# Gated cross-attention with per-head temperatures, followed by a quantized feed-forward block

A Trainium2 kernel in raw Bass, and a series of changes to it. Each change is traced through the code, then its result is given.

The kernel runs one timeline of slots, eight per batch row, and every engine walks the same slots with its own part of the work for several batches at once. TensorE forms queries, keys, values, output projections and back-transposes one after another in the shared PSUM buffer `p_m` (the keys of the first two batches in `p_t`), and scores in `p_s` and `p_t`; ScalarE takes the exponentials, VectorE does reductions and copies out of PSUM, and GpSimd splits operands into bf16 parts and prepares small constants. A small MLP whose products ride in spare columns of `p_o` yields a temperature per batch and head, whose doubled inverse is kept in the ring `ct`. The feed-forward weights are scaled, rounded and clipped during the first rows, and the row tiles of the feed-forward start among the attention's last slots. All order between engines comes from counted semaphores; `ORDER`, `emptied` and `take` decide when `p_m` may be reused.

## The inputs

The reference program's inputs, by name, type and shape:

~~~text
x: float32 [32, 112, 256]
ctx_1024: float32 [32, 375, 256]
g_xattn: float32 [1]
g_ffn: float32 [1]
L0_xattn_Wq: float32 [256, 256]
L0_xattn_bq: float32 [256]
L0_xattn_Wk: float32 [256, 256]
L0_xattn_bk: float32 [256]
L0_xattn_Wv: float32 [256, 256]
L0_xattn_bv: float32 [256]
L0_xattn_Wo: float32 [256, 256]
L0_xattn_bo: float32 [256]
L0_xattn_w1: float32 [64, 3]
L0_xattn_b1: float32 [64]
L0_xattn_w2: float32 [64, 64]
L0_xattn_b2: float32 [64]
L0_xattn_w3: float32 [1, 64]
L0_xattn_b3: float32 [1]
L0_ffn_w_gate: float32 [1024, 256]
L0_ffn_w_up: float32 [1024, 256]
L0_ffn_w_down: float32 [256, 1024]
~~~

## The kernel

This version passes the check below. Parts that the changes do not touch are left out, as marked.

~~~python
import math
from contextlib import ExitStack
import concourse.bass as bass
from concourse import mybir
F32 = mybir.dt.float32
BF16 = mybir.dt.bfloat16
ALU = mybir.AluOpType
ACT = mybir.ActivationFunctionType
AX = mybir.AxisListType
B, SQ, SK, D = 32, 112, 375, 256
H, DK = 16, 16
P = 128
C = D // P
HG = P // DK
KC = 3
KR = P
KEYS = [min(KR, SK - c * KR) for c in range(KC)]
SKP = KC * KR
VW = 32
F = 1024
FC = F // P
DH = 64
LOG_T_MIN, LOG_T_MAX = math.log(0.1), math.log(10.0)
EPS = 1e-5
ROUND = 1.5 * 2.0 ** 23
FLT_MAX = 3.4028234663852886e38
TWO_ONES = 1.0 + 0x3F80 / 2.0 ** 23
PARTS = 3
K_STACK = [0, 1, 2, 0, 1, 0]
STACK = len(K_STACK) * DK
MROW = STACK
SLOTS = 8
RING = 4
KRING = 6
CRING = 6
VRING = 3
SRING = 8
K_AHEAD = 2
Q_AHEAD = 2
V_LAG = 2
BACK = 26
O_LAG = 4
P_LAG = 5
LN_GROUPS = [(0, 1), (1, 4), (4, 10)]
HOMED = 4
LN2 = math.log(2.0)
TILES = B * SQ // P
GROUP = 2
EARLY_TILES = 22
EARLY_GROUPS = EARLY_TILES // GROUP
TAILED = EARLY_GROUPS + 1
HRING, XRING, T_LAG, Y_LAG, YRING = 4, 8, 2, 5, 4
ON_DVE = 7
XSC_MIN = 1e-5 * math.sqrt(EPS)
GROUPS = TILES // GROUP
TAIL = SLOTS * B + 2
def gated_block(nc, x_d, ctx_d, cst, out_d):
    qbounce = nc.dram_tensor("qbounce", (KRING, PARTS, DK * H, SQ), BF16).ap()
    x2_d = nc.dram_tensor("x2_dram", (B, SQ, D), F32).ap()
# ... lines 60 to 62 left out
    with es:
        def sb(name, shape, dt=F32):
            return es.enter_context(nc.sbuf_tensor(name, shape, dt))
        def ps(name, shape, dt=F32):
            return es.enter_context(nc.psum_tensor(name, shape, dt))
        def sem(name):
            return es.enter_context(nc.semaphore(name))
# ... lines 70 to 72 left out
        w1b = sb("w1b_sb", [P, 3, DH])
        w2t, w3b = sb("w2t_sb", [DH, DH]), sb("w3b_sb", [DH, P])
        b1, b2, b3 = sb("b1_sb", [DH, 1]), sb("b2_sb", [DH, 1]), sb("b3_sb", [P, 1])
        gx, tg = sb("gx_sb", [P, 1]), sb("tg_sb", [P, 1])
        ident, identb = sb("ident_sb", [P, P]), sb("identb_sb", [P, P], BF16)
        hmask = sb("hmask_sb", [P, HG])
        st1, mv = sb("st1", [SQ, B, 6]), sb("mv", [SQ, B, 2])
# ... lines 80 to 95 left out
        fa, fb, fc, fd, fe = (sb(f"f{i}", [SQ, 2 * H]) for i in "abcde")
        prod, prodm = sb("prod", [P, 2, C]), sb("prodm", [P, 2, HG, C])
        hid1, hid2 = sb("hid1", [DH, 2 * H]), sb("hid2", [DH, 2 * H])
        ltc = sb("ltc", [P, 2 * H])
        b3c, t_lo, t_hi = sb("b3c", [P, 1]), sb("t_lo", [P, 1]), sb("t_hi", [P, 1])
        ct = sb("ct", [P, RING, H])
        pt = sb("pt", [P, 8, KC, SQ])
        oa = sb("oa", [P, H // 4, SQ])
# ... lines 104 to 107 left out
        LN_REST = LN_GROUPS[-1][1]
        PAIRS = (B - LN_REST) // 2
        x_in_pt = pt[0:SQ, :, :, :].rearrange("s a c q -> s (a c q)")
        passing = [x2[:, :, :], xt[0:SQ, :, :], xm[:, :, :]]
        def x_row(b):
            return x_in_pt[:, b * D:(b + 1) * D]
        FW = D * F // P
# ... lines 115 to 132 left out
        def roomy(ring, elements, bf16=False):
            first = room_at[0]
            each = elements // 2 if bf16 else elements
            room_at[0] = first + ring * each
            view = room.ap().bitcast(BF16) if bf16 else room.ap()
            scale = 2 if bf16 else 1
            return [view[:, scale * (first + i * each):scale * (first + (i + 1) * each)] for i in range(ring)]
# ... lines 140 to 142 left out
        def in_half(h):
            return slice(h * FW // 2, (h + 1) * FW // 2)
        def halves(n):
            return [slice(0, F // 2), slice(F // 2, F)] if n == TILES - 1 else [slice(0, F)]
        def need(k):
            return (P * k + P - 1) // SQ
        def xqt(k):
            slot = k % (GROUP * TAILED)
            home, at = (in_kp, slot) if slot < 17 else (in_kf, slot - 17) if slot < EARLY_TILES else (in_ctx, slot - EARLY_TILES)
            return home[:, at * D:(at + 1) * D].rearrange("p (c r) -> p c r", c=C)
# ... lines 153 to 156 left out
        RIDE, RIDE_H, RIDE_G = SK, H // 4 * SQ, H // 4 * SQ + 2 * H
# ... lines 158 to 160 left out
        t_h1 = p_o[0:DH, RIDE_H:RIDE_H + 2 * H]
        t_h2 = p_o[0:DH, RIDE_G:RIDE_G + 2 * H]
        t_h3 = p_o[:, RIDE_H:RIDE_H + 2 * H]
        OT_AT = 2
        V_AT = {6: (0, V_LAG), 7: (1, V_LAG), 0: (2, V_LAG + 1)}
        V_COPY_AT = {7: (0, V_LAG), 0: (1, V_LAG + 1), 1: (2, V_LAG + 1)}
        last_ride = p_t[1][:, 0:C * SQ].rearrange("p (c q) -> p c q", c=C)
# ... lines 168 to 171 left out
        def st_home(r, i):
            return p_s[1][:, i, :] if r + BACK >= TAIL and r % 2 == 1 else p_t[i][:, :]
        def ride_of(t, m5):
            return last_ride if m5 == B - 1 else tail_ride if t >= TAIL else ride[t % 2]
        def p_xq(i):
            home = p_s[0].ap().bitcast(BF16).rearrange("p b k -> p (b k)") if i < EARLY_GROUPS else p_t[1].ap().bitcast(BF16)
            return home[:, 0:GROUP * D].rearrange("p (g c r) -> p g c r", g=GROUP, c=C)
# ... lines 179 to 197 left out
        s_s, s_max, s_e1, s_bn = sem("s_scores"), sem("s_max"), sem("s_exp1"), sem("s_bn")
        s_mp, s_mpx, s_mt, s_mtc, s_mrow = sem("s_m_split"), sem("s_m_chain"), sem("s_m_transposed"), sem("s_m_copied"), sem("s_m_rows")
        s_feat, s_fx, s_fr = sem("s_feats"), sem("s_feat_chain"), sem("s_feat_recip")
        s_h1, s_g1, s_h2, s_g2, s_h3, s_ltc, s_c = (sem(f"s_mlp_{i}") for i in ("h1", "g1", "h2", "g2", "h3", "logt_clipped", "c"))
        s_st, s_e2, s_pv, s_oc = sem("s_scores_t"), sem("s_exp2"), sem("s_pv"), sem("s_o_copied")
        s_ob, s_rl, s_on, s_onx, s_ong = (sem(f"s_o_{i}") for i in ("back", "recip", "normed", "guard_chain", "guarded"))
        s_ott, s_otc, s_op, s_xb, s_x2 = sem("s_ot"), sem("s_ot_copied"), sem("s_o_projected"), sem("s_xb"), sem("s_x2")
# ... lines 205 to 218 left out
        s_xr = [sem(f"s_f_residual{i}") for i in range(XRING)]
        s_out = [sem(f"s_f_out{i}") for i in range(YRING)]
        WEIGHTS = 11
        PRP_ONES, PRP_ROWS, PRP_VA = 1, 3, 3 + VRING
        WQ, IDB, TGBO, W1B, B3 = 2, 3, 1, 4, 7
        WRAW_AT, ABS_AT, TOT_AT, VA_AT = (6, 1, 3), ((13, 14), (9, 10), (11, 12)), 15, (20, 25, 26)
        SCALE_AT, UNCLIPPED_AT, CLIP_ROWS = ((17, 19), (16, 17), (20, 21)), ((25, 26), (18, 19), (24, 24)), 6
        PAIR_AT, PAIR_BN, PAIR_AGGR, ROWS_AT = 2, 10, 11, 9
        TN_TOT, TN_SCALE, TN_TGD = 2, 3, 4
        LN_DONE = 4 * len(LN_GROUPS)
        LN_VPE, LN_ALL = LN_DONE + 1, LN_DONE + 2
        LN_AT, LN_SQRT_AT, LN_RSTD_AT = (None, -16, -6), (None, -13, -4), (None, None, -4)
        FIRST_STACK, X2_AT = -10, -8
        REST_VAR, REST_SQRT, REST_RSTD = 6 * SLOTS + 6, 6 * SLOTS + 7, 7 * SLOTS + 1
        def ln_group(x):
            return next(i for i, (first, end) in enumerate(LN_GROUPS) if first <= x < end)
        def pair_at(t, lag):
            j, off = divmod(t - PAIR_AT - lag, 3)
            return j if off == 0 and 0 <= j < PAIRS else None
        def count(per_batch, n, extra=0):
            return per_batch * n + extra
        def ring_count(per_use, n, ring):
            return per_use * (n // ring + 1)
        ORDER = ["V2", "Q", "K0", "OP", "K1", "OB", "V0", "V1"]
        OF = {"Q": Q_AHEAD, "V0": -V_LAG, "V1": -V_LAG, "V2": -V_LAG - 1, "OP": -P_LAG, "K0": K_AHEAD, "K1": K_AHEAD, "OB": -O_LAG}
        FIRST, FIRST_KEYS = 2, {-16: (0, 0), -14: (0, 1), -12: (1, 0), -10: (1, 1)}
        def k_home(f, c):
            return p_t[c] if f < FIRST else p_m
        def active(piece, n):
            return 0 <= n + OF[piece] < B
        def emptied(piece, n):
            b = n + OF[piece]
            return {
                "Q": (s_qc, count(1, b, 1)),
                "V0": (s_vc, count(3, b, 1)), "V1": (s_vc, count(3, b, 2)), "V2": (s_vc, count(3, b, 3)),
                "K0": (s_kc, count(2, b, 1)), "K1": (s_kc, count(2, b, 2)),
                "OB": (s_on, count(1, b, 1)), "OP": (s_x2, count(1, b, 1)),
            }[piece]
# ... lines 257 to 265 left out
        def exps_done(t, i):
            return 2 * t + i + 1
        def pair_of(n):
            return n % 2 == 0 and 2 <= n <= B
        def roomy_row(n):
            return pair_of(n) and n < B
        def queries_at(n):
            return 0 if roomy_row(n - 1) else 1
        def turned(t):
            n, p = divmod(t, SLOTS)
            x = n + 1 + Q_AHEAD if p == 7 and pair_of(n) else n + Q_AHEAD if p == 0 and not pair_of(n - 1) else B
            return x if 0 <= x < B else None
        BETWEEN = {SLOTS * (B + 3) + 4: 0, SLOTS * (B + 3) + 6: 1, SLOTS * (B + 3) + 7: 2, SLOTS * (B + 4) + 1: 3, SLOTS * (B + 4) + 2: 4, SLOTS * (B + 4) + 5: 5, SLOTS * (B + 5) + 4: 6, SLOTS * (B + 6) + 4: 7}
        X_AT, SQ_AT = TAIL, 9
        VAR_AT, SQRT_AT, RSTD_AT, RSTD_LATE = SLOTS * B + 6, SLOTS * B + 7, SLOTS * (B + 3) + 2, 18
        IDLE = {TILES: 2, TILES + 3: 1}
        LATE_AT = {10: TAILED, 13: TAILED + 1}
        def stat_slot(b):
            n = b + P_LAG + 2
            return SLOTS * n + 5 if n > B - 2 else SLOTS * (n + n % 2) + 7
        def stat_load_slot(b):
            return SLOTS * (b + P_LAG + 1) + 6 if b + P_LAG + 2 > B - 2 else SLOTS * (b + P_LAG + 2)
        def group_at(t, lag):
            i, odd = divmod(t - X_AT - lag, 2)
            return i if odd == 0 and 0 <= i < TAILED else None
        def timeline(slot, tile):
            for t in range(-SLOTS * K_AHEAD, SLOTS * (B + P_LAG + 1) + 7):
                slot(t)
                if t in BETWEEN:
                    tile(BETWEEN[t])
            for s in range(len(BETWEEN), TILES + Y_LAG + 3):
                tile(s)
        block = es.enter_context(nc.Block())
        @block.sync
        def _(sp):
            def load_ctx(b):
                sp.dma_start(ctxt[:, b % CRING], ctx_d[b].rearrange("(c p) k -> p c k", p=P)).then_inc(s_ctx[b % CRING], 16)
            def load_xa(b):
                sp.dma_start(xa[:, b % 2, :], x_d[b]).then_inc(s_xa[b % 2], 16)
            def load_w(dst, name, done):
                sp.dma_start(dst[:, :, :], cst[name].rearrange("(c p) o -> p c o", p=P)).then_inc(done, 16)
            def load_x(i):
                first, end = LN_GROUPS[i]
                sp.dma_start(x_in_pt[:, first * D:end * D].rearrange("s (b d) -> s b d", d=D), x_d[first:end].rearrange("b s d -> s b d")).then_inc(s_xs[i], 16)
# ... lines 310 to 316 left out
            def load_pair(j):
                if j >= len(passing):
                    sp.wait_ge(s_pbn, count(1, j - len(passing), 1))
                b = LN_REST + 2 * j
                sp.dma_start(passing[j % len(passing)], x_d[b:b + 2].rearrange("b s d -> s b d")).then_inc(s_xp[j % len(passing)], 16)
            def stack_first():
                for i, part in sorted(enumerate(K_STACK), key=lambda s: s[1]):
                    if i == part:
                        sp.wait_ge(*((s_kx, 1), (s_kx, 3), (s_kp2, 1))[part])
                    if i == 1:
                        bounce_q(0)
                    dst = kst[0][i * DK:(i + 1) * DK].rearrange("d (h c) k -> d h c k", c=C)[:, :, 0, 0:SK]
                    sp.dma_start(dst, kp[:, 0, 0, part, :]).then_inc(s_kst[0], 16)
            def stack_k(f, c):
                sp.wait_ge(s_kp2, count(2, f, c + 1))
                for i, part in enumerate(K_STACK):
                    dst = kst[f % KRING][i * DK:(i + 1) * DK].rearrange("d (h c) k -> d h c k", c=C)[:, :, c, 0:SK]
                    sp.dma_start(dst, kp[:, f % 2, c, part, :]).then_inc(s_kst[f % KRING], 16)
            def bounce_q(f):
                sp.wait_ge(s_qp2, count(1, f, 1))
                sp.dma_start(qbounce[f % KRING].rearrange("r (p c) q -> p r (c q)", c=C),
                             qp[:, f % 2].rearrange("p r c q -> p r (c q)")).then_inc(s_qd, 16)
            def load_group(i):
                if i >= 2:
                    sp.wait_ge(s_gx, count(4, i - 2, 1))
                for g in range(GROUP):
                    k = GROUP * i + g
                    sp.dma_start(xl[:, i % 2, g, :], x2_rows[P * k:P * (k + 1)]).then_inc(s_gl[i % 2], 16)
            def slot(t):
# ... lines 346 to 352 left out
                    b = n - 1
                    sp.wait_ge(s_mtc, count(1, b, 1))
                    sp.dma_start(qst[b % KRING][MROW:MROW + PARTS], nmt[:, :]).then_inc(s_mrow, 16)
                if p == 4 and 0 < f < B:
                    bounce_q(f)
                if p == 5 and HOMED <= n + 4 < B:
                    sp.wait_ge(s_xn, count(1, n + 4 - 2, 1))
                    load_xa(n + 4)
                if p == 5 and 0 <= n - 4 < B:
                    m = n - 4
                    if m >= 2:
                        sp.wait_ge(s_x2, count(1, m - 2, 1))
                    else:
                        sp.wait_ge(s_pbn, PAIRS - 2)
                    sp.dma_start(xm[:, m % 2, :], x_d[m]).then_inc(s_xm[m % 2], 16)
                if p == 5 and 0 <= n - P_LAG < B:
                    m5 = n - P_LAG
                    sp.wait_ge(s_x2, count(1, m5, 1))
                    sp.dma_start(x2_d[m5], x2[:, m5 % 2, :]).then_inc(s_x2d[m5 % 2], 16)
                if t == FIRST_STACK:
                    stack_first()
# ... lines 374 to 376 left out
                    stack_k(f, 0)
                if p == 0 and 0 < n + 1 < B:
                    stack_k(n + 1, 1)
                if p == 7 and 0 <= f < B:
                    sp.wait_ge(s_qd, count(16, f, 16))
                    for row, first in ((0, 0), (3, 1), (5, 2)):
                        src = qbounce[f % KRING][first:PARTS].rearrange("r (d h) q -> (r d) (h q)", d=DK)
                        dst = qst[f % KRING][row * DK:(row + PARTS - first) * DK].rearrange("p h q -> p (h q)")
                        sp.dma_start(dst, src).then_inc(s_qst[f % KRING], 16)
                j = pair_at(t, 0)
                if j is not None:
                    load_pair(j)
                if 1 <= t - ROWS_AT + 1 < KRING:
                    if t == ROWS_AT:
                        sp.wait_ge(s_prp, PRP_ROWS)
                    sp.dma_start(kst[t - ROWS_AT + 1][MROW:MROW + PARTS], kst[0][MROW:MROW + PARTS]).then_inc(s_ones, 16)
                for k in range(TILES):
# ... lines 394 to 431 left out
        def _(pool):
            nc.gpsimd.memset(ones, 1.0).then_inc(s_prp, 1)
            pool.wait_ge(s_prp, PRP_ONES)
            nc.gpsimd.memset(stacks[0:MROW + PARTS, :, :, SK:SKP].rearrange("p i h k -> p (i h) k"), 0.0).then_inc(s_prp, 1)
            pool.wait_ge(s_prp, PRP_ONES + 1)
            nc.gpsimd.memset(room[MROW:MROW + PARTS, 0:H * SKP // 2], TWO_ONES).then_inc(s_prp, 1)
            pool.wait_ge(s_prp, PRP_ROWS)
            def split_k(b, c):
                pool.wait_ge(s_kc, count(2, b, c + 1))
                if b == 1 and c == 0:
                    pool.wait_ge(s_kp2, 2)
                if b >= 2:
                    pool.wait_ge(s_kst[(b - 2) % KRING], ring_count(192, b - 2, KRING))
                hi, mid, lo = (kp[:, b % 2, c, i] for i in range(PARTS))
                done = count(6, b, 3 * c) if b == 0 else count(6, b, 3 * c - 3)
                nc.gpsimd.tensor_scalar(hi, kf[:, c], 1.0, 0.0, ALU.mult, ALU.add).then_inc(s_kx, 1)
                pool.wait_ge(s_kx, done + 1)
                nc.gpsimd.tensor_tensor(kf[:, c], kf[:, c], hi, ALU.subtract).then_inc(s_kx, 1)
                pool.wait_ge(s_kx, done + 2)
                nc.gpsimd.tensor_scalar(mid, kf[:, c], 1.0, 0.0, ALU.mult, ALU.add).then_inc(s_kx, 1)
                pool.wait_ge(s_kx, done + 3)
                nc.gpsimd.tensor_tensor(lo, kf[:, c], mid, ALU.subtract).then_inc(s_kp2, 1)
# ... lines 454 to 468 left out
            def slot(t):
# ... lines 470 to 481 left out
                    nc.gpsimd.tensor_scalar(nmp[:, 1], nmr[:, :], 1.0, 0.0, ALU.mult, ALU.add).then_inc(s_mpx, 1)
                    pool.wait_ge(s_mpx, count(3, b, 3))
                    nc.gpsimd.tensor_tensor(nmp[:, 2], nmr[:, :], nmp[:, 1], ALU.subtract).then_inc(s_mp, 1)
                if p == 6 and 0 < n + K_AHEAD < B:
                    split_k(n + K_AHEAD, 1)
                if p == 1 and 0 <= m5 < B:
                    if m5 == 0:
                        pool.wait_ge(s_smallw, TGBO)
                    else:
                        pool.wait_ge(s_x2, count(1, m5))
                    pool.wait_ge(s_xm[m5 % 2], ring_count(16, m5, 2))
                    nc.gpsimd.tensor_tensor(xm[:, m5 % 2, :], xm[:, m5 % 2, :], bo[0:SQ, :], ALU.add).then_inc(s_xb, 1)
                if p == 3 and 0 < n + Q_AHEAD < B:
                    split_q(n + Q_AHEAD)
                if p == 2 and pair_of(n):
# ... lines 497 to 499 left out
                    def upto(i):
                        pool.wait_ge(s_fx, 9 * (j - 1) + i)
# ... lines 502 to 504 left out
                    else:
                        pool.wait_ge(s_h1, j - 1)
                    nc.gpsimd.tensor_scalar(fe[:, :], me, even / odd, 0.0, ALU.mult, ALU.add).then_inc(s_fx, 1)
                    nc.gpsimd.tensor_tensor(fb[:, :], me, mo, ALU.subtract).then_inc(s_fx, 1)
# ... lines 509 to 537 left out
                if p == 7 and 0 <= m < B:
                    pool.wait_ge(s_on, count(1, m, 1))
                    nc.gpsimd.tensor_scalar(onn[:, :], on[:, :], 0.0, -FLT_MAX, ALU.min, ALU.max).then_inc(s_onx, 1)
                    nc.gpsimd.tensor_scalar(on[:, :], on[:, :], FLT_MAX, 0.0, ALU.min, ALU.max).then_inc(s_onx, 1)
                    if m > 0:
                        pool.wait_ge(s_ott, count(1, m))
                    pool.wait_ge(s_onx, count(2, m, 2))
                    nc.gpsimd.tensor_tensor(ong[:, :], onn[:, :], on[:, :], ALU.add).then_inc(s_ong, 1)
                if t == 13:
                    pool.wait_ge(s_w, 16 * WEIGHTS)
                    pool.wait_ge(s_pra, 1)
                    nc.gpsimd.tensor_scalar(bo[:, :], bo[:, :], tg[:, 0:1], 0.0, ALU.mult, ALU.add).then_inc(s_smallw, 1)
                    for j, s in enumerate((1.0 / (SQ * SK), -1.0 / SQ, 1.0 / (SQ * (SK - 1.0) * (SK // 2) ** 2))):
                        nc.gpsimd.tensor_scalar(w1b[:, j], w1b[:, j], s, 0.0, ALU.mult, ALU.add).then_inc(s_smallw, 1)
                    for dst, s in ((b3c, LN2), (t_lo, LOG_T_MIN), (t_hi, LOG_T_MAX)):
                        nc.gpsimd.tensor_scalar(dst[:, :], b3[:, :], -1.0, s, ALU.mult, ALU.add).then_inc(s_smallw, 1)
                for h in range(2):
                    if t == SCALE_AT[0][h]:
                        pool.wait_ge(s_tn, TN_SCALE)
# ... lines 557 to 559 left out
                    nc.gpsimd.tensor_scalar(wq8[2][:, in_half(1)], wraw[2][:, in_half(1)], 1.0, -ROUND, ALU.mult, ALU.add).then_inc(s_raw2, 1)
                for i in range(VRING):
                    if t == VA_AT[i]:
                        pool.wait_ge(s_raw, (2, 3, 3)[i])
                        if i == 2:
                            pool.wait_ge(s_raw2, 1)
                        pool.wait_ge(s_prp, PRP_ROWS + i)
                        nc.gpsimd.memset(va[i][:, :, :, DK:VW], 1.0).then_inc(s_prp, 1)
                j = n - CLIP_ROWS
                if p == 7 and 0 <= j < 6:
                    i, h = (1, 2, 0)[j // 2], j % 2
                    pool.wait_ge(s_raw, 5)
                    pool.wait_ge(s_raw2, 1)
                    nc.gpsimd.tensor_scalar(wq8[i][:, in_half(h)], wq8[i][:, in_half(h)], 1.0, -1.0, ALU.min, ALU.max).then_inc(s_fw, 1)
                i = group_at(t, 2)
                if i is not None:
                    quant_group(i)
            def quant_group(i):
                pool.wait_ge(s_gr, count(1, i, 1))
                if i == 0:
                    pool.wait_ge(s_qd, 16 * B)
                nc.gpsimd.tensor_scalar(fxn[:, i % 2], fxn[:, i % 2], ROUND + 127.0, ROUND - 128.0, ALU.min, ALU.max).then_inc(s_gk, 1)
                pool.wait_ge(s_gk, count(1, i, 1))
                if i >= 2:
                    pool.wait_ge(s_gt, count(1, i - 2, 1))
                nc.gpsimd.tensor_scalar(fxq[:, i % 2], fxn[:, i % 2], 1.0, -ROUND, ALU.mult, ALU.add).then_inc(s_gq, 1)
            def tile(s):
                n = s - 1
                if 0 <= n < TILES:
# ... lines 589 to 591 left out
                    half = halves(n)[0]
                    nc.gpsimd.tensor_scalar(hr[n % HRING][:, half], hr[n % HRING][:, half], ROUND + 127.0, ROUND - 128.0, ALU.min, ALU.max).then_inc(s_hcl, 1)
                    pool.wait_ge(s_hcl, count(1, n, 1))
                    nc.gpsimd.tensor_scalar(hq[n % HRING][:, half], hr[n % HRING][:, half], 1.0, -ROUND, ALU.mult, ALU.add).then_inc(s_hq, 1)
# ... lines 596 to 606 left out
        def _(dve):
            steps = [0]
            def chain(ins, done, at):
                steps[0] += 1
                ins.then_inc(done, 1)
                dve.wait_ge(done, at)
# ... lines 613 to 622 left out
            def ln_rstd(i):
                first, end = LN_GROUPS[i]
                dve.wait_ge(s_lnq, i + 1)
                chain(nc.vector.reciprocal(rstd[:, first:end], sdev[0:SQ, first:end]), s_ln, count(4, i, 4))
# ... lines 627 to 632 left out
            def split_first_q():
                lo, mid, hi = (qp[:, 0, i] for i in range(PARTS))
                chain(nc.vector.tensor_copy(hi, qf[:, :, :]), s_qx, 1)
                dve.wait_ge(s_qs, 1)
                chain(nc.vector.tensor_tensor(qf[:, :, :], qf[:, :, :], hi, ALU.subtract), s_qx, 2)
                chain(nc.vector.tensor_copy(mid, qf[:, :, :]), s_qx, 3)
                nc.vector.tensor_tensor(lo, qf[:, :, :], mid, ALU.subtract).then_inc(s_qp2, 1)
            def split_first_k():
                hi, mid, lo = (kp[:, 0, 1, i] for i in range(PARTS))
                dve.wait_ge(s_kc, 2)
                chain(nc.vector.tensor_copy(hi, kf[:, 1]), s_kd, 1)
                chain(nc.vector.tensor_tensor(kf[:, 1], kf[:, 1], hi, ALU.subtract), s_kd, 2)
                chain(nc.vector.tensor_copy(mid, kf[:, 1]), s_kd, 3)
                dve.wait_ge(s_kp2, 1)
                nc.vector.tensor_tensor(lo, kf[:, 1], mid, ALU.subtract).then_inc(s_kp2, 1)
            def setup(t):
# ... lines 649 to 676 left out
                if t == REST_VAR:
                    dve.wait_ge(s_pag, PAIRS)
                    nc.vector.tensor_scalar(vpe[0:SQ, LN_REST:B], mv[:, LN_REST:B, 1], EPS, None, ALU.add).then_inc(s_ln, 1)
                if t == REST_RSTD:
                    dve.wait_ge(s_lnq, len(LN_GROUPS) + 1)
                    nc.vector.reciprocal(rstd[:, LN_REST:B], sdev[0:SQ, LN_REST:B]).then_inc(s_ln, 1)
            def slot(t):
                n, p = divmod(t, SLOTS)
                m, m5 = n - O_LAG, n - P_LAG
                def copy_v(b, ch):
                    if ch == 0 and b < VRING:
                        dve.wait_ge(s_prp, PRP_ROWS + b + 1)
                    if ch == 0 and b >= VRING:
                        dve.wait_ge(s_pv, count(4, b - VRING, 4))
                    dve.wait_ge(s_vmm, count(3, b, ch + 1))
                    nc.vector.tensor_tensor(va[b % VRING][0:KEYS[ch], ch, :, 0:DK], p_m[0:KEYS[ch], 0:D].rearrange("k (h d) -> k h d", d=DK),
                                            bv[0:KEYS[ch], :].rearrange("k (h d) -> k h d", d=DK), ALU.add).then_inc(s_vc, 1)
# ... lines 694 to 697 left out
                            copy_v(n - lag, 2)
                    elif 0 <= n - lag < B:
                        copy_v(n - lag, ch)
                if p == queries_at(n) + 1 and 0 <= n + Q_AHEAD < B:
                    b = n + Q_AHEAD
                    dve.wait_ge(s_qmm, count(1, b, 1))
                    if b > 0:
                        dve.wait_ge(s_qp2, count(1, b))
                    nc.vector.tensor_tensor(qf[:, :, :], p_m[:, 0:C * SQ].rearrange("p (c q) -> p c q", c=C),
                                            bq[:, :].unsqueeze(2).to_broadcast([P, C, SQ]), ALU.add).then_inc(s_qc, 1)
                    dve.wait_ge(s_qc, count(1, b, 1))
                    nc.vector.tensor_reduce(sumq[:, b % SRING, :], qf[:, :, :], axis=AX.X, op=ALU.add).then_inc(s_qs, 1)
                if p == 4 and 0 <= m5 < B:
                    dve.wait_ge(s_op, count(1, m5, 1))
                    dve.wait_ge(s_xb, count(1, m5, 1))
                    if m5 >= 2:
                        dve.wait_ge(s_x2d[m5 % 2], ring_count(16, m5 - 2, 2))
                    nc.vector.scalar_tensor_tensor(out=x2[:, m5 % 2, :], in0=p_m[0:SQ, 0:D], scalar=tg[0:SQ, 0:1], in1=xm[:, m5 % 2, :],
                                                   op0=ALU.mult, op1=ALU.add).then_inc(s_x2, 1)
                if p == 6 and 0 <= m < B:
                    ob = p_m[0:SQ, 0:H * VW].rearrange("q (h v) -> q h v", v=VW)
                    dve.wait_ge(s_ob, count(1, m, 1))
                    nc.vector.reciprocal(rl[:, :], ob[:, :, DK]).then_inc(s_rl, 1)
# ... lines 721 to 726 left out
                    j = n // 2
                    dve.wait_ge(s_fx, 9 * (j - 1) + 3)
                    nc.vector.reciprocal(fa[:, :], fa[:, :]).then_inc(s_fr, 1)
                if p == 0 and pair_of(n - 1):
                    j = (n - 1) // 2
                    if j == 1:
                        dve.wait_ge(s_smallw, B3)
                    else:
                        dve.wait_ge(s_c, j - 1)
                    dve.wait_ge(s_h3, j)
                    nc.vector.tensor_scalar(ltc[:, :], t_h3, t_lo[:, 0:1], t_hi[:, 0:1], ALU.max, ALU.min).then_inc(s_ltc, 1)
                if 0 <= t - 2 < SLOTS * B:
                    nb, pb = divmod(t - 2, SLOTS)
                    for i in range(2):
# ... lines 741 to 745 left out
                if p == OT_AT and 0 <= m5 < B:
                    dve.wait_ge(s_ott, count(1, m5, 1))
                    if m5 > 0:
                        dve.wait_ge(s_op, count(1, m5))
                    nc.vector.tensor_copy(ot[:, :, :], ride_of(t, m5)).then_inc(s_otc, 1)
                x = turned(t)
                if x is not None:
# ... lines 753 to 769 left out
                if t == TOT_AT:
                    dve.wait_ge(s_tot, 1)
                    nc.vector.tensor_scalar(wtot[:, :], p_t[0][:, 0:3], 1.0 / (D * F), None, ALU.mult).then_inc(s_tn, 1)
                    dve.wait_ge(s_tn, 1)
                    nc.vector.tensor_scalar(wtot[:, :], wtot[:, :], 1e-5, None, ALU.max).then_inc(s_tn, 1)
                    dve.wait_ge(s_tn, TN_TOT)
                    nc.vector.reciprocal(wscale[:, :], wtot[:, :]).then_inc(s_tn, 1)
# ... lines 777 to 788 left out
            def rows_var(first, end, j):
                dve.wait_ge(s_ag, end)
                nc.vector.tensor_scalar(vpe2[:, first:end], mv2[:, first:end, 1], EPS, None, ALU.add).then_inc(s_ln2, 1)
# ... lines 792 to 884 left out
        def _(act):
            def load_w(dst, name, done):
                act.dma_start(dst[:, :, :], cst[name].rearrange("(c p) o -> p c o", p=P)).then_inc(done, 16)
            def load(dst, name, done):
                act.dma_start(dst[:, :], cst[name]).then_inc(done, 16)
            def root(first, end):
                nc.scalar.activation(sdev[0:SQ, first:end], vpe[0:SQ, first:end], ACT.Sqrt).then_inc(s_lnq, 1)
            def stack_first():
                act.wait_ge(s_prp, PRP_ONES + 1)
                for i, part in sorted(enumerate(K_STACK), key=lambda s: s[1]):
                    if i == part:
                        act.wait_ge(*((s_kd, 1), (s_kd, 3), (s_kp2, 2))[part])
                    dst = kst[0][i * DK:(i + 1) * DK].rearrange("d (h c) k -> d h c k", c=C)[:, :, 1, 0:SK]
                    act.dma_start(dst, kp[:, 0, 1, part, :]).then_inc(s_kst[0], 16)
# ... lines 899 to 906 left out
            def slot(t):
# ... lines 908 to 911 left out
                if t == 0:
                    act.wait_ge(s_gfl, 32)
                    nc.scalar.activation(tg[:, :], gx[:, :], ACT.Tanh).then_inc(s_pra, 1)
                    nc.scalar.activation(tgf[:, :], gf[:, :], ACT.Tanh).then_inc(s_pra, 1)
                if t == -2:
# ... lines 917 to 950 left out
                if p == 7 and pair_of(n):
                    act.wait_ge(s_h2, n // 2)
                    if n > 2:
                        act.wait_ge(s_h3, n // 2 - 1)
                    nc.scalar.activation(hid2[:, :], t_h2, ACT.Gelu, bias=b2[:, 0:1]).then_inc(s_g2, 1)
                if t == REST_SQRT:
                    act.wait_ge(s_ln, LN_VPE)
                    root(LN_REST, B)
                if t == SQRT_AT:
                    act.wait_ge(s_ln2, 1)
                    nc.scalar.activation(sdev2[:, 0:EARLY_TILES], vpe2[:, 0:EARLY_TILES], ACT.Sqrt).then_inc(s_sq2, 1)
                if p == 1 and pair_of(n - 1):
                    act.wait_ge(s_ltc, (n - 1) // 2)
                    r0 = (n - 3) % RING
                    nc.scalar.activation(ct[:, r0:r0 + 2].rearrange("p b h -> p (b h)"), ltc[:, :], ACT.Exp, scale=-1.0, bias=b3c[:, 0:1]).then_inc(s_c, 1)
                if p == 2 and 0 <= n - 1 < B:
                    b = n - 1
                    act.wait_ge(s_mt, count(1, b, 1))
                    if b > 0:
                        act.wait_ge(s_mrow, count(16, b))
                    nc.scalar.copy(nmt[:, :], t_m).then_inc(s_mtc, 1)
                if p == 4 and 0 <= m < B:
                    act.wait_ge(s_pv, count(4, m, 4))
                    if m > 0:
                        act.wait_ge(s_ob, count(1, m))
                    nc.scalar.copy(oa[:, :, :], o_acc).then_inc(s_oc, 1)
                r = t - BACK - 1
                if 0 <= r < SLOTS * B:
# ... lines 979 to 981 left out
                    for i in range(2):
                        h = 2 * pr + i
                        act.wait_ge(s_st, count(2 * SLOTS, nr, h + 1))
                        if h == 0 and nr % 2 == 0:
                            act.wait_ge(s_c, nr // 2 + 1)
                        if r == 0 and i == 0:
                            act.wait_ge(s_raw, 5)
                        nc.scalar.activation(pt[:, (2 * r + i) % 8], st_home(r, i)[:, 0:KC * SQ].rearrange("k (c q) -> k c q", c=KC), ACT.Exp,
                                             scale=ct[:, nr % RING, h:h + 1]).then_inc(s_e2, 1)
                if 0 <= t - 1 < SLOTS * B:
                    ne, pe_ = divmod(t - 1, SLOTS)
# ... lines 993 to 995 left out
                    for i in range(2):
                        h = 2 * pe_ + i
                        nc.scalar.activation(ex[0:SQ, 2 * ((t - 1) % 2) + i, :], p_s[(t - 1) % 2][0:SQ, i, 0:SK], ACT.Exp,
                                             bias=nm[:, ne % RING, h:h + 1]).then_inc(s_e1, 1)
                if copying and 0 < t < BACK:
                    copy_k()
                for i in (1, 2, 0):
                    for h in range(2):
# ... lines 1004 to 1007 left out
                        if t == SCALE_AT[i][h] and i > 0:
                            act.wait_ge(s_tn, TN_SCALE)
                            nc.scalar.activation(wraw[i][:, half], wraw[i][:, half], ACT.Copy, scale=wscale[:, i:i + 1], bias=ROUND).then_inc(s_scl, 1)
                        if t == UNCLIPPED_AT[i][h] and (i, h) != (2, 1):
                            if i == 0:
# ... lines 1013 to 1015 left out
                            act.wait_ge(s_abs, 6)
                            nc.scalar.activation(wq8[i][:, half], wraw[i][:, half], ACT.Copy, bias=-ROUND).then_inc(s_raw, 1)
                if p == 6 and pair_of(n):
                    act.wait_ge(s_h1, n // 2)
                    if n == 2:
                        act.wait_ge(s_w, 16 * WEIGHTS)
# ... lines 1022 to 1027 left out
            def round_group(i):
                act.wait_ge(s_gx, count(4, i, 4))
                for g in range(GROUP):
                    k = GROUP * i + g
                    last = nc.scalar.activation(fxn[:, i % 2, g], fxn[:, i % 2, g], ACT.Copy, scale=xinv[:, k:k + 1], bias=ROUND)
                last.then_inc(s_gr, 1)
# ... lines 1034 to 1065 left out
        def _(pe):
# ... lines 1067 to 1069 left out
            def take(piece, n):
                free = before(piece, n)
                if free is not None:
                    pe.wait_ge(*free)
# ... lines 1074 to 1083 left out
            def slot(t):
# ... lines 1085 to 1138 left out
                def scores_t():
                    nr, pr = divmod(r, SLOTS)
                    if pr == 0:
                        pe.wait_ge(s_mrow, count(16, nr, 16))
                        if nr == 0:
                            pe.wait_ge(s_prp, PRP_ROWS)
                            pe.wait_ge(s_ones, 16 * (KRING - 1))
                            pe.wait_ge(s_tn, 1)
                    for i in range(2):
                        h = 2 * pr + i
                        same = r - 1 if t <= TAIL else r - 2
                        if t == TAIL + 1:
                            pe.wait_ge(s_e1, 2 * SLOTS * B)
                        elif r > 0:
                            pe.wait_ge(s_e2, 2 * same + i + 1)
                        for c in range(KC):
                            last = mm(st_home(r, i)[:, c * SQ:(c + 1) * SQ], kst[nr % KRING][:, h, c * KR:(c + 1) * KR], qst[nr % KRING][:, h, :], start=True, stop=True)
                        last.then_inc(s_st, 1)
                weighted = 0 <= g < SLOTS * B and g % 2 == 1
                if 0 <= r < SLOTS * B and t >= TAIL:
                    scores_t()
                if p == 1 and pair_of(n - 1):
                    pe.wait_ge(s_ltc, (n - 1) // 2)
                if p == 3 and 0 <= n - 1 < B:
                    pe.wait_ge(s_mtc, count(1, n - 1, 1))
                if weighted and p != 7:
                    pv()
                if p == 1 and 0 <= n - 1 < B:
                    if n == 1:
                        pe.wait_ge(s_pre, IDB)
                    if 0 <= n - O_LAG - 1:
                        pe.wait_ge(s_oc, min(n - O_LAG, B))
                    pe.wait_ge(s_mp, count(1, n - 1, 1))
                    nc.tensor.transpose(t_m, nmp[:, :, :].rearrange("q r h -> q (r h)"), identb[0:SQ, 0:SQ]).then_inc(s_mt, 1)
                if p == 7 and pair_of(n):
                    pe.wait_ge(s_g1, n // 2)
                    mm(t_h2, w2t[:, :], hid1[:, :], start=True, stop=True).then_inc(s_h2, 1)
                if p == queries_at(n) and active("Q", n):
                    take("Q", n)
                    if n + Q_AHEAD == 0:
                        pe.wait_ge(s_pre, WQ)
                    pe.wait_ge(s_xtc, count(1, n + Q_AHEAD, 1))
                    for c in range(C):
                        for k in range(C):
                            last = mm(p_m[:, c * SQ:(c + 1) * SQ], wq[:, k, c * P:(c + 1) * P], xnt[:, k, :], start=(k == 0), stop=(k == C - 1))
                    last.then_inc(s_qmm, 1)
                def value(ch, v, row):
                    take(f"V{ch}", row)
                    if v == 0 and ch == 0:
                        pe.wait_ge(s_w, 16 * WEIGHTS)
                    for k in range(C):
                        last = mm(p_m[0:KEYS[ch], 0:D], ctxt[:, v % CRING, k, ch * KR:ch * KR + KEYS[ch]], wv[:, k, :], start=(k == 0), stop=(k == C - 1))
                    last.then_inc(s_vmm, 1)
                if p in V_AT and active(f"V{V_AT[p][0]}", n) and not (p == 0 and roomy_row(n - 1)):
                    value(V_AT[p][0], n - V_AT[p][1], n)
                if p == 3 and active("OP", n):
                    take("OP", n)
                    pe.wait_ge(s_otc, count(1, m5, 1))
                    for k in range(C):
                        last = mm(p_m[0:SQ, 0:D], ot[:, k, :], wo[:, k, :], start=(k == 0), stop=(k == C - 1))
# ... lines 1199 to 1206 left out
                    for k in range(C):
                        last = mm(p_m[:, 0:SK], wk[:, k, c * P:(c + 1) * P], ctxt[:, f % CRING, k, :], start=(k == 0), stop=(k == C - 1))
                    last.then_inc(s_kmm, 1)
                if p == 5 and active("OB", n):
                    take("OB", n)
                    pe.wait_ge(s_oc, count(1, m, 1))
                    for g4 in range(H // 4):
                        last = nc.tensor.transpose(p_m[0:SQ, g4 * P:(g4 + 1) * P], oa[:, g4, :], ident[:, :])
                    last.then_inc(s_ob, 1)
                if p == 5 and pair_of(n):
                    j = n // 2
                    if j == 1:
                        pe.wait_ge(s_smallw, W1B)
                    if 0 <= m:
                        pe.wait_ge(s_oc, min(count(1, m, 1), B))
                    pe.wait_ge(s_mtc, count(1, n - 1, 1))
                    pe.wait_ge(s_feat, 2 * j)
# ... lines 1224 to 1226 left out
                    mm(t_h1, w1b[0:SQ, 1], nm[:, r0:r0 + 2].rearrange("q b h -> q (b h)"), start=False, stop=False)
                    mm(t_h1, w1b[0:SQ, 2], fd[:, :], start=False, stop=True).then_inc(s_h1, 1)
                if weighted and p == 7:
                    if pair_of(n):
                        pe.wait_ge(s_g2, n // 2)
                    pv()
                if p == 7 and pair_of(n):
                    if roomy_row(n):
                        value(2, n + 1 - V_AT[0][1], n + 1)
                    pe.wait_ge(s_g2, n // 2)
                    mm(t_h3, w3b[:, :], hid2[:, :], start=True, stop=True).then_inc(s_h3, 1)
                if 0 <= r < SLOTS * B and t < TAIL:
                    scores_t()
                if t == TOT_AT:
                    pe.wait_ge(s_abs, 6)
                    pe.wait_ge(s_prp, PRP_ONES)
                    mm(p_t[0][:, 0:3], ones, wsum[:, 0, :], start=True, stop=False)
                    mm(p_t[0][:, 0:3], ones, wsum[:, 1, :], start=False, stop=True).then_inc(s_tot, 1)
# ... lines 1245 to 1251 left out
            def transpose_group(i):
                pe.wait_ge(s_gq, count(1, i, 1))
                if i > 0:
                    pe.wait_ge(s_gc, count(1, i))
                for g in range(GROUP):
                    for c in range(C):
                        last = nc.tensor.transpose(p_xq(i)[:, g, c, :], fxq[:, i % 2, g, c * P:(c + 1) * P], identb[:, :])
                last.then_inc(s_gt, 1)
            def product(dst, wm, n):
                for hf in range(2):
                    for k in range(C):
                        last = nc.tensor.matmul(dst[:, hf, :], xqt(n)[:, k, :], wq8[wm][:, k * F + hf * 512:k * F + (hf + 1) * 512],
                                                start=(k == 0), stop=(k == C - 1))
                return last
# ... lines 1266 to 1305 left out
def kernel(x, ctx_1024, g_xattn, g_ffn, L0_xattn_Wq, L0_xattn_bq, L0_xattn_Wk, L0_xattn_bk, L0_xattn_Wv, L0_xattn_bv,
# ... lines 1307 to 1311 left out
    def rows(a, n=P):
        a = np.asarray(a).reshape(-1)
        return np.broadcast_to(a, (n, a.size))
    def by_tile(w):
        w = np.asarray(w)
        return w.reshape(HG, C, DK, -1).transpose(1, 2, 0, 3).reshape(D, -1)
    arrays = {
# ... lines 1319 to 1328 left out
        "ident": np.eye(P, dtype=np.float32), "hmask": np.tile(np.eye(HG, dtype=np.float32), (DK, 1)),
# ... lines 1330 to 1332 left out
    aps = {k[:-5]: nc.dram_tensor(k, a.shape, mybir.dt.from_np(a.dtype), kind="ExternalInput").ap() for k, a in arrays.items()}
    out = nc.dram_tensor("out_dram", (B, SQ, D), F32, kind="ExternalOutput").ap()
# ... lines 1335 to 1337 left out
~~~

## The check

Each version is built for the chip and then run in the instruction-level simulator with its race detector on. The run must end, and the outputs must be finite and agree with the reference within bounds. A version can fail by a data race (a PSUM bank conflict among them), a semaphore race, a deadlock, NaN or inf, wrong values, a read of memory that it has not written, or a refusal by the build. The simulator fills memory that was never written with NaN and refuses most reads of bytes that still belong to an earlier tile.

## Change 1, to the kernel above

This one passes the check and is taken as given; a later change starts from it.

~~~diff
--- before.py
+++ after.py
@@ -73,7 +73,7 @@
         w1b = sb("w1b_sb", [P, 3, DH])
         w2t, w3b = sb("w2t_sb", [DH, DH]), sb("w3b_sb", [DH, P])
         b1, b2, b3 = sb("b1_sb", [DH, 1]), sb("b2_sb", [DH, 1]), sb("b3_sb", [P, 1])
-        gx, tg = sb("gx_sb", [P, 1]), sb("tg_sb", [P, 1])
+        gx, tg, ln2 = sb("gx_sb", [P, 1]), sb("tg_sb", [P, 1]), sb("ln2_sb", [P, 1])
         ident, identb = sb("ident_sb", [P, P]), sb("identb_sb", [P, P], BF16)
         hmask = sb("hmask_sb", [P, HG])
         st1, mv = sb("st1", [SQ, B, 6]), sb("mv", [SQ, B, 2])
~~~

## Change 2, on top of change 1

This one passes the check and is taken as given; a later change starts from it.

~~~diff
--- before.py
+++ after.py
@@ -96,8 +96,7 @@
         fa, fb, fc, fd, fe = (sb(f"f{i}", [SQ, 2 * H]) for i in "abcde")
         prod, prodm = sb("prod", [P, 2, C]), sb("prodm", [P, 2, HG, C])
         hid1, hid2 = sb("hid1", [DH, 2 * H]), sb("hid2", [DH, 2 * H])
-        ltc = sb("ltc", [P, 2 * H])
-        b3c, t_lo, t_hi = sb("b3c", [P, 1]), sb("t_lo", [P, 1]), sb("t_hi", [P, 1])
+        lt, ltc = sb("lt", [P, 2 * H]), sb("ltc", [P, 2 * H])
         ct = sb("ct", [P, RING, H])
         pt = sb("pt", [P, 8, KC, SQ])
         oa = sb("oa", [P, H // 4, SQ])
@@ -198,7 +197,7 @@
         s_s, s_max, s_e1, s_bn = sem("s_scores"), sem("s_max"), sem("s_exp1"), sem("s_bn")
         s_mp, s_mpx, s_mt, s_mtc, s_mrow = sem("s_m_split"), sem("s_m_chain"), sem("s_m_transposed"), sem("s_m_copied"), sem("s_m_rows")
         s_feat, s_fx, s_fr = sem("s_feats"), sem("s_feat_chain"), sem("s_feat_recip")
-        s_h1, s_g1, s_h2, s_g2, s_h3, s_ltc, s_c = (sem(f"s_mlp_{i}") for i in ("h1", "g1", "h2", "g2", "h3", "logt_clipped", "c"))
+        s_h1, s_g1, s_h2, s_g2, s_h3, s_lt, s_ltx, s_c = (sem(f"s_mlp_{i}") for i in ("h1", "g1", "h2", "g2", "h3", "logt", "clip", "c"))
         s_st, s_e2, s_pv, s_oc = sem("s_scores_t"), sem("s_exp2"), sem("s_pv"), sem("s_o_copied")
         s_ob, s_rl, s_on, s_onx, s_ong = (sem(f"s_o_{i}") for i in ("back", "recip", "normed", "guard_chain", "guarded"))
         s_ott, s_otc, s_op, s_xb, s_x2 = sem("s_ot"), sem("s_ot_copied"), sem("s_o_projected"), sem("s_xb"), sem("s_x2")
@@ -219,8 +218,8 @@
         s_xr = [sem(f"s_f_residual{i}") for i in range(XRING)]
         s_out = [sem(f"s_f_out{i}") for i in range(YRING)]
         WEIGHTS = 11
-        PRP_ONES, PRP_ROWS, PRP_VA = 1, 3, 3 + VRING
-        WQ, IDB, TGBO, W1B, B3 = 2, 3, 1, 4, 7
+        PRP_ONES, PRP_ROWS, PRP_LN2, PRP_VA = 1, 3, 4, 4 + VRING
+        WQ, IDB, TGBO, W1B = 2, 3, 1, 4
         WRAW_AT, ABS_AT, TOT_AT, VA_AT = (6, 1, 3), ((13, 14), (9, 10), (11, 12)), 15, (20, 25, 26)
         SCALE_AT, UNCLIPPED_AT, CLIP_ROWS = ((17, 19), (16, 17), (20, 21)), ((25, 26), (18, 19), (24, 24)), 6
         PAIR_AT, PAIR_BN, PAIR_AGGR, ROWS_AT = 2, 10, 11, 9
@@ -436,6 +435,8 @@
             pool.wait_ge(s_prp, PRP_ONES + 1)
             nc.gpsimd.memset(room[MROW:MROW + PARTS, 0:H * SKP // 2], TWO_ONES).then_inc(s_prp, 1)
             pool.wait_ge(s_prp, PRP_ROWS)
+            nc.gpsimd.memset(ln2[:, :], LN2).then_inc(s_prp, 1)
+            pool.wait_ge(s_prp, PRP_LN2)
             def split_k(b, c):
                 pool.wait_ge(s_kc, count(2, b, c + 1))
                 if b == 1 and c == 0:
@@ -482,6 +483,12 @@
                     nc.gpsimd.tensor_scalar(nmp[:, 1], nmr[:, :], 1.0, 0.0, ALU.mult, ALU.add).then_inc(s_mpx, 1)
                     pool.wait_ge(s_mpx, count(3, b, 3))
                     nc.gpsimd.tensor_tensor(nmp[:, 2], nmr[:, :], nmp[:, 1], ALU.subtract).then_inc(s_mp, 1)
+                if p == 1 and pair_of(n - 1):
+                    j = (n - 1) // 2
+                    pool.wait_ge(s_lt, j)
+                    if j > 1:
+                        pool.wait_ge(s_c, j - 1)
+                    nc.gpsimd.tensor_scalar(ltc[:, :], lt[:, :], LOG_T_MIN, LOG_T_MAX, ALU.max, ALU.min).then_inc(s_ltx, 1)
                 if p == 6 and 0 < n + K_AHEAD < B:
                     split_k(n + K_AHEAD, 1)
                 if p == 1 and 0 <= m5 < B:
@@ -549,8 +556,6 @@
                     nc.gpsimd.tensor_scalar(bo[:, :], bo[:, :], tg[:, 0:1], 0.0, ALU.mult, ALU.add).then_inc(s_smallw, 1)
                     for j, s in enumerate((1.0 / (SQ * SK), -1.0 / SQ, 1.0 / (SQ * (SK - 1.0) * (SK // 2) ** 2))):
                         nc.gpsimd.tensor_scalar(w1b[:, j], w1b[:, j], s, 0.0, ALU.mult, ALU.add).then_inc(s_smallw, 1)
-                    for dst, s in ((b3c, LN2), (t_lo, LOG_T_MIN), (t_hi, LOG_T_MAX)):
-                        nc.gpsimd.tensor_scalar(dst[:, :], b3[:, :], -1.0, s, ALU.mult, ALU.add).then_inc(s_smallw, 1)
                 for h in range(2):
                     if t == SCALE_AT[0][h]:
                         pool.wait_ge(s_tn, TN_SCALE)
@@ -563,7 +568,7 @@
                         pool.wait_ge(s_raw, (2, 3, 3)[i])
                         if i == 2:
                             pool.wait_ge(s_raw2, 1)
-                        pool.wait_ge(s_prp, PRP_ROWS + i)
+                        pool.wait_ge(s_prp, PRP_LN2 + i)
                         nc.gpsimd.memset(va[i][:, :, :, DK:VW], 1.0).then_inc(s_prp, 1)
                 j = n - CLIP_ROWS
                 if p == 7 and 0 <= j < 6:
@@ -727,14 +732,6 @@
                     j = n // 2
                     dve.wait_ge(s_fx, 9 * (j - 1) + 3)
                     nc.vector.reciprocal(fa[:, :], fa[:, :]).then_inc(s_fr, 1)
-                if p == 0 and pair_of(n - 1):
-                    j = (n - 1) // 2
-                    if j == 1:
-                        dve.wait_ge(s_smallw, B3)
-                    else:
-                        dve.wait_ge(s_c, j - 1)
-                    dve.wait_ge(s_h3, j)
-                    nc.vector.tensor_scalar(ltc[:, :], t_h3, t_lo[:, 0:1], t_hi[:, 0:1], ALU.max, ALU.min).then_inc(s_ltc, 1)
                 if 0 <= t - 2 < SLOTS * B:
                     nb, pb = divmod(t - 2, SLOTS)
                     for i in range(2):
@@ -959,10 +956,17 @@
                 if t == SQRT_AT:
                     act.wait_ge(s_ln2, 1)
                     nc.scalar.activation(sdev2[:, 0:EARLY_TILES], vpe2[:, 0:EARLY_TILES], ACT.Sqrt).then_inc(s_sq2, 1)
-                if p == 1 and pair_of(n - 1):
-                    act.wait_ge(s_ltc, (n - 1) // 2)
+                if p == 0 and pair_of(n - 1):
+                    act.wait_ge(s_h3, (n - 1) // 2)
+                    if n > 3:
+                        act.wait_ge(s_ltx, (n - 1) // 2 - 1)
+                    nc.scalar.activation(lt[:, :], t_h3, ACT.Identity, bias=b3[:, 0:1]).then_inc(s_lt, 1)
+                if p == 2 and pair_of(n - 1):
+                    if n == 3:
+                        act.wait_ge(s_prp, PRP_LN2)
+                    act.wait_ge(s_ltx, (n - 1) // 2)
                     r0 = (n - 3) % RING
-                    nc.scalar.activation(ct[:, r0:r0 + 2].rearrange("p b h -> p (b h)"), ltc[:, :], ACT.Exp, scale=-1.0, bias=b3c[:, 0:1]).then_inc(s_c, 1)
+                    nc.scalar.activation(ct[:, r0:r0 + 2].rearrange("p b h -> p (b h)"), ltc[:, :], ACT.Exp, scale=-1.0, bias=ln2[:, 0:1]).then_inc(s_c, 1)
                 if p == 2 and 0 <= n - 1 < B:
                     b = n - 1
                     act.wait_ge(s_mt, count(1, b, 1))
@@ -1158,7 +1162,7 @@
                 if 0 <= r < SLOTS * B and t >= TAIL:
                     scores_t()
                 if p == 1 and pair_of(n - 1):
-                    pe.wait_ge(s_ltc, (n - 1) // 2)
+                    pe.wait_ge(s_lt, (n - 1) // 2)
                 if p == 3 and 0 <= n - 1 < B:
                     pe.wait_ge(s_mtc, count(1, n - 1, 1))
                 if weighted and p != 7:
~~~

## Change 3, on top of change 2

~~~diff
--- before.py
+++ after.py
@@ -690,7 +690,7 @@
                 m, m5 = n - O_LAG, n - P_LAG
                 def copy_v(b, ch):
                     if ch == 0 and b < VRING:
-                        dve.wait_ge(s_prp, PRP_ROWS + b + 1)
+                        dve.wait_ge(s_prp, PRP_LN2 + b + 1)
                     if ch == 0 and b >= VRING:
                         dve.wait_ge(s_pv, count(4, b - VRING, 4))
                     dve.wait_ge(s_vmm, count(3, b, ch + 1))
~~~

The change makes `copy_v` wait for `s_prp` at `PRP_LN2 + b + 1` instead of `PRP_ROWS + b + 1` for the first `VRING` batches. Two things are to be checked: whether that count is the one left by the memset of `va[b]`, and whether GpSimd reaches that memset without waiting for anything VectorE does only after `copy_v`.

The printed `s_prp` increments are GpSimd memsets in program order: `ones` makes 1, `stacks` 2, `room` 3, `ln2` 4. Then `va[0]`, `va[1]` and `va[2]`, in slots `VA_AT` = 20, 25 and 26, make 5, 6 and 7. The memset of `va[i]` itself waits for `PRP_LN2 + i`, the count just before it. `copy_v(b, 0)` waits for `PRP_LN2 + b + 1`, which is 5 + b, so it is the count that the memset of `va[b]` leaves.

VectorE calls `copy_v(b, 0)` in slots 23, 31 and 39. The memset of `va[0]` waits for `s_raw` at 2, which ScalarE raises in slots 18 and 19. In slot 25 GpSimd waits for `s_lt` at 1 and then `s_raw` at 3; ScalarE raises both from slot 24, behind its wait for `s_h3` at 1. TensorE's `t_h3` product belongs to slot 23, after values of batch 0, whose copies need `s_prp` only at 5. `va[2]` adds `s_raw2`, raised by GpSimd itself. No memset stands behind the copy that waits for it.

Verdict: it passes the check.

Result: the version passed the check.

## Change 4, to the kernel above

~~~diff
--- before.py
+++ after.py
@@ -38,7 +38,7 @@
 K_AHEAD = 2
 Q_AHEAD = 2
 V_LAG = 2
-BACK = 26
+BACK = 24
 O_LAG = 4
 P_LAG = 5
 LN_GROUPS = [(0, 1), (1, 4), (4, 10)]
@@ -161,7 +161,7 @@
         t_h1 = p_o[0:DH, RIDE_H:RIDE_H + 2 * H]
         t_h2 = p_o[0:DH, RIDE_G:RIDE_G + 2 * H]
         t_h3 = p_o[:, RIDE_H:RIDE_H + 2 * H]
-        OT_AT = 2
+        OT_AT = 0
         V_AT = {6: (0, V_LAG), 7: (1, V_LAG), 0: (2, V_LAG + 1)}
         V_COPY_AT = {7: (0, V_LAG), 0: (1, V_LAG + 1), 1: (2, V_LAG + 1)}
         last_ride = p_t[1][:, 0:C * SQ].rearrange("p (c q) -> p c q", c=C)
~~~

The change lowers `BACK` from 26 to 24, so that the transposed scores and what follows them run two slots earlier, and sets `OT_AT` to 0. Two things are to be checked: whether the five `s_raw` increments awaited before ScalarE's first `pt` write can all arrive before it, and whether `ride_of` names at `OT_AT` the place that the transposes wrote.

The printed increments of `s_raw` are ScalarE's own: its writes of `wq8[i][:, half]` in the slots of `UNCLIPPED_AT`, all halves but `(2, 1)`. These are slots 18 and 19 for `i` = 1, 24 for `i` = 2, and 25 and 26 for `i` = 0, five in all. ScalarE's transposed exponentials use `r = t - BACK - 1`, so with `BACK` = 24 the first stands in slot 25, where it meets `act.wait_ge(s_raw, 5)`. That block precedes the `UNCLIPPED_AT` loop within `slot`.

On arrival the count can be 3. The fourth increment stands further down slot 25 and the fifth in slot 26, both behind the wait on the same engine. ScalarE waits for itself. TensorE runs `scores_t` for `r` = 0 in slot 24; in slot 25 it waits for `s_e2` at 2 * 0 + 0 + 1 = 1, the increment of the blocked Exp, and stops too.

`ride_of` at `OT_AT` = 0 is first asked for `m5` = 0, in row 5, slot 40. The engines that depend on these two never get there.

Verdict: it deadlocks.

Result: the version deadlocked.

~~~text
DeadlockException: Deadlock detected!
simulate(): machine quiescent with 35 timeline(s) still parked — deadlock:
  core 0 I-10300: parked on DeviceAcquire { device: Engine { engine: PE, component: WAIT_STAGE }, role: OTHER, parts: DeviceParts { mask: 65535, mode: 0 } }
  core 0 I-10300: parked on SemWait { wait: SyncWait { sync_type: semaphore, id: 179, ant_name: Some("s_exp2"), wait_mode: sem_ge_imm, wait_value: Some(1), wait_reg: None }, receive_overhead_ns: 29 }
  core 0 I-10301: parked on DeviceAcquire { device: Engine { engine: PE, component: WAIT_STAGE }, role: OTHER, parts: DeviceParts { mask: 65535, mode: 0 } }
  core 0 I-10302: parked on DeviceAcquire { device: Engine { engine: PE, component: WAIT_STAGE }, role: OTHER, parts: DeviceParts { mask: 65535, mode: 0 } }
[cut]
~~~

## Change 5, to the kernel above

~~~diff
--- before.py
+++ after.py
@@ -239,7 +239,7 @@
             return per_batch * n + extra
         def ring_count(per_use, n, ring):
             return per_use * (n // ring + 1)
-        ORDER = ["V2", "Q", "K0", "OP", "K1", "OB", "V0", "V1"]
+        ORDER = ["V2", "OP", "K0", "OB", "K1", "Q", "V0", "V1"]
         OF = {"Q": Q_AHEAD, "V0": -V_LAG, "V1": -V_LAG, "V2": -V_LAG - 1, "OP": -P_LAG, "K0": K_AHEAD, "K1": K_AHEAD, "OB": -O_LAG}
         FIRST, FIRST_KEYS = 2, {-16: (0, 0), -14: (0, 1), -12: (1, 0), -10: (1, 1)}
         def k_home(f, c):
@@ -270,21 +270,23 @@
         def roomy_row(n):
             return pair_of(n) and n < B
         def queries_at(n):
-            return 0 if roomy_row(n - 1) else 1
+            return 5 if n >= 0 else 1
+        def queried(t, lag):
+            n, p = divmod(t - lag, SLOTS)
+            return n + Q_AHEAD if p == queries_at(n) and 0 <= n + Q_AHEAD < B else None
         def turned(t):
             n, p = divmod(t, SLOTS)
-            x = n + 1 + Q_AHEAD if p == 7 and pair_of(n) else n + Q_AHEAD if p == 0 and not pair_of(n - 1) else B
-            return x if 0 <= x < B else None
-        BETWEEN = {SLOTS * (B + 3) + 4: 0, SLOTS * (B + 3) + 6: 1, SLOTS * (B + 3) + 7: 2, SLOTS * (B + 4) + 1: 3, SLOTS * (B + 4) + 2: 4, SLOTS * (B + 4) + 5: 5, SLOTS * (B + 5) + 4: 6, SLOTS * (B + 6) + 4: 7}
+            return n + Q_AHEAD if p == (3 if n >= 0 else 0) and 0 <= n + Q_AHEAD < B else None
+        BETWEEN = {SLOTS * (B + 3) + 2: 0, SLOTS * (B + 3) + 4: 1, SLOTS * (B + 3) + 5: 2, SLOTS * (B + 3) + 7: 3, SLOTS * (B + 4): 4, SLOTS * (B + 4) + 3: 5, SLOTS * (B + 5) + 2: 6, SLOTS * (B + 6) + 2: 7}
         X_AT, SQ_AT = TAIL, 9
-        VAR_AT, SQRT_AT, RSTD_AT, RSTD_LATE = SLOTS * B + 6, SLOTS * B + 7, SLOTS * (B + 3) + 2, 18
+        VAR_AT, SQRT_AT, RSTD_AT, RSTD_LATE = SLOTS * B + 6, SLOTS * B + 7, SLOTS * (B + 3), 18
         IDLE = {TILES: 2, TILES + 3: 1}
         LATE_AT = {10: TAILED, 13: TAILED + 1}
         def stat_slot(b):
             n = b + P_LAG + 2
-            return SLOTS * n + 5 if n > B - 2 else SLOTS * (n + n % 2) + 7
+            return SLOTS * n + 3 if n > B - 2 else SLOTS * (n + n % 2) + 7
         def stat_load_slot(b):
-            return SLOTS * (b + P_LAG + 1) + 6 if b + P_LAG + 2 > B - 2 else SLOTS * (b + P_LAG + 2)
+            return SLOTS * (b + P_LAG + 1) + 4 if b + P_LAG + 2 > B - 2 else SLOTS * (b + P_LAG + 2)
         def group_at(t, lag):
             i, odd = divmod(t - X_AT - lag, 2)
             return i if odd == 0 and 0 <= i < TAILED else None
~~~

The change reorders `ORDER`, moves `queries_at` and `turned` to later slots for `n >= 0`, adds `queried`, and shifts `BETWEEN` and some tail slots earlier. Two things are to be checked: whether `ORDER` lists the pieces as TensorE's `slot` issues them into `p_m`, and whether `split_q` and `bounce_q`, at their slots, wait only for work that does not wait on them.

All these pieces share `p_m`, and `take` holds a piece until the nearest active one named ahead of it in `ORDER` has been emptied. The new list puts "OB" ahead of "K1". The diff moves neither on TensorE: OB still stands under `if p == 5 and active("OB", n)`, and K1 is issued ahead of it, as the kernel's own `ORDER` records.

`OF["OB"]` is -4, so OB is first active in row 4, for batch 0. There K1 of batch 6 waits for `emptied("OB", 4)`, which is `s_on` at `count(1, 0, 1)` = 1. VectorE takes OB out of `p_m` only after `dve.wait_ge(s_ob, count(1, m, 1))`, also 1, and `s_ob` is raised by OB's transposes, behind K1 on TensorE. The circle is closed. K0 is set behind OP in the same way, but OP is first active in row 5, so row 4 is met first.

In row 4 `split_q(6)` stands in slot 35 and `bounce_q(6)`, waiting for `s_qp2` at 7, in slot 36. Their queries come in slot 37, behind the blocked K1, so both stay parked as well.

Verdict: it deadlocks.

Result: the version deadlocked.

~~~text
DeadlockException: Deadlock detected!
simulate(): machine quiescent with 32 timeline(s) still parked — deadlock:
  core 0 I-10500: parked on DeviceAcquire { device: Engine { engine: PE, component: WAIT_STAGE }, role: OTHER, parts: DeviceParts { mask: 65535, mode: 0 } }
  core 0 I-10500: parked on SemWait { wait: SyncWait { sync_type: semaphore, id: 184, ant_name: Some("s_o_normed"), wait_mode: sem_ge_imm, wait_value: Some(1), wait_reg: None }, receive_overhead_ns: 29 }
  core 0 I-10501: parked on DeviceAcquire { device: Engine { engine: PE, component: WAIT_STAGE }, role: OTHER, parts: DeviceParts { mask: 65535, mode: 0 } }
  core 0 I-10503: parked on DeviceAcquire { device: Engine { engine: PE, component: WAIT_STAGE }, role: OTHER, parts: DeviceParts { mask: 65535, mode: 0 } }
[cut]
~~~

## Change 6, to the kernel above

~~~diff
--- before.py
+++ after.py
@@ -220,7 +220,7 @@
         s_out = [sem(f"s_f_out{i}") for i in range(YRING)]
         WEIGHTS = 11
         PRP_ONES, PRP_ROWS, PRP_VA = 1, 3, 3 + VRING
-        WQ, IDB, TGBO, W1B, B3 = 2, 3, 1, 4, 7
+        WQ, IDB, TGBO, W1B, B3 = 2, 3, 1, 4, 5
         WRAW_AT, ABS_AT, TOT_AT, VA_AT = (6, 1, 3), ((13, 14), (9, 10), (11, 12)), 15, (20, 25, 26)
         SCALE_AT, UNCLIPPED_AT, CLIP_ROWS = ((17, 19), (16, 17), (20, 21)), ((25, 26), (18, 19), (24, 24)), 6
         PAIR_AT, PAIR_BN, PAIR_AGGR, ROWS_AT = 2, 10, 11, 9
~~~

The change lowers `B3`, the `s_smallw` count for which VectorE waits before its first clip into `ltc`, from 7 to 5. Two things are to be checked: whether `t_lo` and `t_hi` are both written before VectorE's first clip reads them, and whether `b3c` is written before ScalarE's first Exp into `ct`, which waits on `s_ltc`, reads it as bias.

In slot 13 GpSimd raises `s_smallw` once for `bo`, three times for `w1b`, then for `b3c`, `t_lo` and `t_hi`, making 5, 6 and 7. Of these last three, a wait for 5 therefore covers `b3c` alone. VectorE's first clip stands in row 3, `p` = 0, slot 24. One slot earlier, in slot 23, VectorE runs `copy_v(0, 0)`, which waits for `s_prp` at `PRP_ROWS + 0 + 1` = 4.

That fourth count comes from the memset of `va[0]` in GpSimd's slot 20, after the three setup memsets. It follows slot 13 on the same queue. The Trainium skill's "GPSIMD Engine Reference" states that a core starts an instruction once its share of the previous one is finished, and that completion needs all eight cores. With `s_prp` at 4, `t_lo` and `t_hi` are written, and VectorE reaches the clip only past that wait.

ScalarE's first Exp into `ct`, in slot 25, waits for `s_ltc` at 1. The clip raises that count after VectorE's own wait for `s_smallw` at 5, the increment of the `b3c` write. The bias is in place before it is read.

Verdict: it passes the check.

Result: the version passed the check.
